# Attention phase: probability-times-value product computed transposed in four column groups, with the q turns and layer-norm steps rescheduled

A Trainium2 kernel in raw Bass, reviewed for correctness before it was run.

## The reference

~~~python
import numpy as np
import jax
import jax.numpy as jnp
def _softmax(x, axis=-1):
    return jax.nn.softmax(x, axis=axis)
def _gelu(x):
    return jax.nn.gelu(x, approximate=True)
def _silu(x):
    return jax.nn.silu(x)
def _sigmoid(x):
    return jax.nn.sigmoid(x)
def _layernorm(x, axis=-1, eps=1e-05):
    m = jnp.mean(x, axis=axis, keepdims=True)
    v = jnp.var(x, axis=axis, keepdims=True)
    return (x - m) / jnp.sqrt(v + eps)
def _scatter_add(tgt, idx, src, axis=0):
    return tgt.at[idx].add(src)
def _segment_sum(src, seg, n):
    return jax.ops.segment_sum(src, seg, n)
kernel_name = 'mk_flamingo_gated_d2_seqx_r8_92971e'
def setup_inputs(seed: int=0):
    np.random.seed(seed)
    _w = jnp.asarray
    def _rec_inputs():
        import jax
        import jax.numpy as jnp
        _rk = jax.random.key(seed)
        x = -0.0002928 + 1 * jax.random.normal(jax.random.fold_in(_rk, 1), (16, 128, 256), jnp.float32)
        _lenS = 128 - jax.random.randint(jax.random.fold_in(_rk, 7), (16,), 0, max(1, 128 // 4) + 1, jnp.int32)
        _lenS2 = 128 - jax.random.randint(jax.random.fold_in(_rk, 8), (16,), 0, max(1, 128 // 4) + 1, jnp.int32)
        fside_S2_0 = -0.00337071 + 1.01897 * jax.random.normal(jax.random.fold_in(_rk, 11), (128,), jnp.float32)
        _ctx_2048P = jax.random.normal(jax.random.fold_in(_rk, 12), (16, 16, 256), jnp.float32)
        _ctx_2048c = jax.random.dirichlet(jax.random.fold_in(_rk, 512), 0.3 * jnp.ones((16,), jnp.float32), (16, 128))
        _ctx_2048t = jnp.einsum('bsk,bkd->bsd', _ctx_2048c, _ctx_2048P)
        _ctx_2048t = _ctx_2048t * jax.lax.rsqrt(jnp.mean(jnp.square(_ctx_2048t)) + 1e-12) * 0.953939
        ctx_2048 = 0.000675642 + 1.00031 * (_ctx_2048t + 0.3 * jax.random.normal(jax.random.fold_in(_rk, 612), (16, 128, 256), jnp.float32))
        _g = jax.random.normal(jax.random.fold_in(_rk, 9001), (2, 2), jnp.float32)
        _g = jnp.sign(_g) * jnp.maximum(jnp.abs(_g), 1.0) + (_g == 0) * 1.0
        g_xattn = _g[0]
        g_ffn = _g[1]
        return (x, fside_S2_0, ctx_2048, g_xattn, g_ffn)
    x, fside_S2_0, ctx_2048, g_xattn, g_ffn = _rec_inputs()
    def _L0_xattn_setup():
        import jax, jax.numpy as jnp
        import numpy as np
        key = jax.random.key(seed)
        ks = jax.random.split(key, 5)
        B, D, L, NH = (2, 128, 256, 8)
        H = D // NH
        return {'v': jax.random.normal(ks[0], (B, D, L), jnp.float32), 'k': jax.random.normal(ks[1], (H, L), jnp.float32) * 0.1, 'bias': jax.random.normal(ks[2], (D,), jnp.float32), 'x1': jax.random.normal(ks[3], (B, D, L), jnp.float32), 'x2': jax.random.normal(ks[4], (B, D, L), jnp.float32), 'num_heads': NH}
    _L0_xattn_all = _L0_xattn_setup()
    _L0_xattn_in = {k: v for k, v in _L0_xattn_all.items() if k in ('k',)}
    del _L0_xattn_all
    def _L0_ffn_setup():
        import jax, jax.numpy as jnp
        import numpy as np
        B, S, H = (2, 128, 256)
        E, K = (8, 2)
        F = 176
        FS = 704
        NORM_TOPK = False
        def _swiglu(x, wg, wu, wd):
            return jax.nn.silu(x @ wg) * (x @ wu) @ wd
        key = jax.random.key(seed)
        ks = jax.random.split(key, 9)
        s = 0.02
        return {'hidden_states': jax.random.normal(ks[0], (B, S, H), dtype=jnp.float32), 'Wr': jax.random.normal(ks[1], (H, E), dtype=jnp.float32) * s, 'Wg': jax.random.normal(ks[2], (E, H, F), dtype=jnp.float32) * s, 'Wu': jax.random.normal(ks[3], (E, H, F), dtype=jnp.float32) * s, 'Wd': jax.random.normal(ks[4], (E, F, H), dtype=jnp.float32) * s, 'Sg': jax.random.normal(ks[5], (H, FS), dtype=jnp.float32) * s, 'Su': jax.random.normal(ks[6], (H, FS), dtype=jnp.float32) * s, 'Sd': jax.random.normal(ks[7], (FS, H), dtype=jnp.float32) * s, 'Wsg': jax.random.normal(ks[8], (H, 1), dtype=jnp.float32) * s}
    _L0_ffn_all = _L0_ffn_setup()
    _L0_ffn_in = {k: v for k, v in _L0_ffn_all.items() if k in ('Wr', 'Wg', 'Wu', 'Wd', 'Sg', 'Su', 'Sd', 'Wsg')}
    del _L0_ffn_all
    def _L1_xattn_setup():
        import math
        import jax, jax.numpy as jnp
        import numpy as np
        HEADS = 16
        MASKED_BIAS = -10000.0
        def _mha(q, k, v):
            B, Sq, D = q.shape
            Sk = k.shape[-2]
            hd = D // HEADS
            qh = q.reshape(B, Sq, HEADS, hd).transpose(0, 2, 1, 3)
            kh = k.reshape(B, Sk, HEADS, hd).transpose(0, 2, 1, 3)
            vh = v.reshape(B, Sk, HEADS, hd).transpose(0, 2, 1, 3)
            scores = jnp.einsum('bhqd,bhkd->bhqk', qh, kh) / math.sqrt(hd)
            qi = jnp.arange(Sq)[:, None] + (Sk - Sq)
            ki = jnp.arange(Sk)[None, :]
            causal = ki <= qi
            scores = jnp.where(causal[None, None], scores, jnp.asarray(MASKED_BIAS, scores.dtype))
            attn = jax.nn.softmax(scores, axis=-1)
            out = jnp.einsum('bhqk,bhkd->bhqd', attn, vh)
            return out.transpose(0, 2, 1, 3).reshape(B, Sq, D)
        key = jax.random.key(seed)
        kq, kk, kv = jax.random.split(key, 3)
        B, S, D = (4, 128, 256)
        q = jax.random.normal(kq, (B, S, D), dtype=jnp.float32)
        k = jax.random.normal(kk, (B, S, D), dtype=jnp.float32)
        v = jax.random.normal(kv, (B, S, D), dtype=jnp.float32)
        return {'q': q, 'k': k, 'v': v}
    _L1_xattn_all = _L1_xattn_setup()
    _L1_xattn_in = {k: v for k, v in _L1_xattn_all.items() if k in ()}
    del _L1_xattn_all
    def _L1_ffn_setup():
        import jax, jax.numpy as jnp
        import numpy as np
        NUM_EXPERTS = 8
        TOP_K = 2
        LORA_ALPHA = 2.0
        LORA_RANK = 16
        D_MODEL = 256
        D_HIDDEN = 704
        key = jax.random.key(seed)
        ks = jax.random.split(key, 11)
        B, S, D, H, E, R = (2, 128, D_MODEL, D_HIDDEN, NUM_EXPERTS, LORA_RANK)
        sd = 1.0 / np.sqrt(D)
        sh = 1.0 / np.sqrt(H)
        x = jax.random.normal(ks[0], (B, S, D), jnp.float32)
        gate_w = jax.random.normal(ks[1], (E, D), jnp.float32) * sd
        w_up = jax.random.normal(ks[2], (H, D), jnp.float32) * sd
        w_gate = jax.random.normal(ks[3], (H, D), jnp.float32) * sd
        w_down = jax.random.normal(ks[4], (D, H), jnp.float32) * sh
        up_A = jax.random.normal(ks[5], (E, R, D), jnp.float32) * sd
        up_B = jax.random.normal(ks[6], (E, H, R), jnp.float32) * 0.02
        gate_A = jax.random.normal(ks[7], (E, R, D), jnp.float32) * sd
        gate_B = jax.random.normal(ks[8], (E, H, R), jnp.float32) * 0.02
        down_A = jax.random.normal(ks[9], (E, R, H), jnp.float32) * sh
        down_B = jax.random.normal(ks[10], (E, D, R), jnp.float32) * 0.02
        return {'x': x, 'gate_w': gate_w, 'w_up': w_up, 'w_gate': w_gate, 'w_down': w_down, 'up_A': up_A, 'up_B': up_B, 'gate_A': gate_A, 'gate_B': gate_B, 'down_A': down_A, 'down_B': down_B}
    _L1_ffn_all = _L1_ffn_setup()
    _L1_ffn_in = {k: v for k, v in _L1_ffn_all.items() if k in ('gate_w', 'w_up', 'w_gate', 'w_down', 'up_A', 'up_B', 'gate_A', 'gate_B', 'down_A', 'down_B')}
    del _L1_ffn_all
    return {'x': x, 'fside_S2_0': fside_S2_0, 'ctx_2048': ctx_2048, 'g_xattn': g_xattn, 'g_ffn': g_ffn, 'L0_xattn_k': _L0_xattn_in['k'], 'L0_ffn_Wr': _L0_ffn_in['Wr'], 'L0_ffn_Wg': _L0_ffn_in['Wg'], 'L0_ffn_Wu': _L0_ffn_in['Wu'], 'L0_ffn_Wd': _L0_ffn_in['Wd'], 'L0_ffn_Sg': _L0_ffn_in['Sg'], 'L0_ffn_Su': _L0_ffn_in['Su'], 'L0_ffn_Sd': _L0_ffn_in['Sd'], 'L0_ffn_Wsg': _L0_ffn_in['Wsg'], 'L1_ffn_gate_w': _L1_ffn_in['gate_w'], 'L1_ffn_w_up': _L1_ffn_in['w_up'], 'L1_ffn_w_gate': _L1_ffn_in['w_gate'], 'L1_ffn_w_down': _L1_ffn_in['w_down'], 'L1_ffn_up_A': _L1_ffn_in['up_A'], 'L1_ffn_up_B': _L1_ffn_in['up_B'], 'L1_ffn_gate_A': _L1_ffn_in['gate_A'], 'L1_ffn_gate_B': _L1_ffn_in['gate_B'], 'L1_ffn_down_A': _L1_ffn_in['down_A'], 'L1_ffn_down_B': _L1_ffn_in['down_B']}
def reference(x, fside_S2_0, ctx_2048, g_xattn, g_ffn, L0_xattn_k, L0_ffn_Wr, L0_ffn_Wg, L0_ffn_Wu, L0_ffn_Wd, L0_ffn_Sg, L0_ffn_Su, L0_ffn_Sd, L0_ffn_Wsg, L1_ffn_gate_w, L1_ffn_w_up, L1_ffn_w_gate, L1_ffn_w_down, L1_ffn_up_A, L1_ffn_up_B, L1_ffn_gate_A, L1_ffn_gate_B, L1_ffn_down_A, L1_ffn_down_B):
    import jax
    import jax.numpy as jnp
    def _L0_xattn_ref(v, k, bias, x1, x2, num_heads):
        import jax, jax.numpy as jnp
        import numpy as np
        B, D, L = v.shape
        H = D // num_heads
        fft_size = 2 * L
        vr = v.reshape(B, H, num_heads, L)
        x1r = x1.reshape(B, H, num_heads, L)
        x2r = x2.reshape(B, H, num_heads, L)
        kv = vr[:, :, :, None, :] * x2r[:, :, None, :, :]
        k_f = jnp.fft.rfft(k.astype(jnp.float32), n=fft_size)
        y = jnp.fft.irfft(jnp.fft.rfft(kv, n=fft_size) * k_f[None, :, None, None, :], n=fft_size)[..., :L]
        skip = bias.astype(jnp.float32).reshape(H, num_heads)[None, :, :, None, None]
        y = y + kv * skip
        out = jnp.einsum('bhijl,bhil->bhjl', y, x1r)
        return out.reshape(B, D, L)
    def _L0_ffn_ref(hidden_states, Wr, Wg, Wu, Wd, Sg, Su, Sd, Wsg):
        import jax, jax.numpy as jnp
        import numpy as np
        B, S, H = (2, 128, 256)
        E, K = (8, 2)
        F = 176
        FS = 704
        NORM_TOPK = False
        def _swiglu(x, wg, wu, wd):
            return jax.nn.silu(x @ wg) * (x @ wu) @ wd
        b, s, h = hidden_states.shape
        x = hidden_states.reshape(-1, h)
        router_logits = x @ Wr
        probs = jax.nn.softmax(router_logits.astype(jnp.float32), axis=-1)
        routing_weights, selected = jax.lax.top_k(probs, K)
        if NORM_TOPK:
            routing_weights = routing_weights / routing_weights.sum(-1, keepdims=True)
        routing_weights = routing_weights.astype(x.dtype)
        C = jnp.einsum('tk,tke->te', routing_weights, jax.nn.one_hot(selected, E, dtype=x.dtype))
        expert_out = jax.vmap(lambda wg, wu, wd: _swiglu(x, wg, wu, wd))(Wg, Wu, Wd)
        moe_out = jnp.einsum('te,eth->th', C, expert_out)
        shared = _swiglu(x, Sg, Su, Sd)
        shared = jax.nn.sigmoid(x @ Wsg) * shared
        out = (moe_out + shared).reshape(b, s, h)
        return out
    def _L1_xattn_ref(q, k, v):
        import math
        import jax, jax.numpy as jnp
        import numpy as np
        HEADS = 16
        MASKED_BIAS = -10000.0
        def _mha(q, k, v):
            B, Sq, D = q.shape
            Sk = k.shape[-2]
            hd = D // HEADS
            qh = q.reshape(B, Sq, HEADS, hd).transpose(0, 2, 1, 3)
            kh = k.reshape(B, Sk, HEADS, hd).transpose(0, 2, 1, 3)
            vh = v.reshape(B, Sk, HEADS, hd).transpose(0, 2, 1, 3)
            scores = jnp.einsum('bhqd,bhkd->bhqk', qh, kh) / math.sqrt(hd)
            qi = jnp.arange(Sq)[:, None] + (Sk - Sq)
            ki = jnp.arange(Sk)[None, :]
            causal = ki <= qi
            scores = jnp.where(causal[None, None], scores, jnp.asarray(MASKED_BIAS, scores.dtype))
            attn = jax.nn.softmax(scores, axis=-1)
            out = jnp.einsum('bhqk,bhkd->bhqd', attn, vh)
            return out.transpose(0, 2, 1, 3).reshape(B, Sq, D)
        return _mha(q, k, v)
    def _L1_ffn_ref(x, gate_w, w_up, w_gate, w_down, up_A, up_B, gate_A, gate_B, down_A, down_B):
        import jax, jax.numpy as jnp
        import numpy as np
        NUM_EXPERTS = 8
        TOP_K = 2
        LORA_ALPHA = 2.0
        LORA_RANK = 16
        D_MODEL = 256
        D_HIDDEN = 704
        B, S, D = x.shape
        H = w_up.shape[0]
        gate_logits = jnp.einsum('bsd,ed->bse', x, gate_w)
        topw, sel = jax.lax.top_k(gate_logits, TOP_K)
        topw = jax.nn.softmax(topw.astype(jnp.float32), axis=1).astype(x.dtype)
        xt = x.reshape(-1, D)
        wf = topw.reshape(-1, TOP_K)
        sf = sel.reshape(-1, TOP_K)
        base_up = xt @ w_up.T
        base_gate = xt @ w_gate.T
        mixed_h = jnp.zeros((xt.shape[0], H), x.dtype)
        lora_down = jnp.zeros_like(xt)
        for e in range(NUM_EXPERTS):
            c = jnp.sum(jnp.where(sf == e, wf, 0.0), axis=1)
            lo_up = LORA_ALPHA * (xt @ up_A[e].T @ up_B[e].T)
            lo_gate = LORA_ALPHA * (xt @ gate_A[e].T @ gate_B[e].T)
            h_e = jax.nn.silu(base_up + lo_up) * (base_gate + lo_gate)
            ch = c[:, None] * h_e
            mixed_h = mixed_h + ch
            lora_down = lora_down + LORA_ALPHA * (ch @ down_A[e].T @ down_B[e].T)
        out = mixed_h @ w_down.T + lora_down
        return out.reshape(B, S, D)
    x = x + jnp.tanh(g_xattn[0]) * _L0_xattn_ref(_layernorm(x, axis=-1), L0_xattn_k, fside_S2_0, ctx_2048, ctx_2048, 8)
    x = x + jnp.tanh(g_ffn[0]) * _L0_ffn_ref(_layernorm(x, axis=-1), L0_ffn_Wr, L0_ffn_Wg, L0_ffn_Wu, L0_ffn_Wd, L0_ffn_Sg, L0_ffn_Su, L0_ffn_Sd, L0_ffn_Wsg)
    x = x + jnp.tanh(g_xattn[1]) * _L1_xattn_ref(_layernorm(x, axis=-1), ctx_2048, ctx_2048)
    x = x + jnp.tanh(g_ffn[1]) * _L1_ffn_ref(_layernorm(x, axis=-1), L1_ffn_gate_w, L1_ffn_w_up, L1_ffn_w_gate, L1_ffn_w_down, L1_ffn_up_A, L1_ffn_up_B, L1_ffn_gate_A, L1_ffn_gate_B, L1_ffn_down_A, L1_ffn_down_B)
    return x
_drawn_inputs = setup_inputs
def setup_inputs(seed=0):
    import zlib
    import numpy as np
    out = dict(_drawn_inputs(seed))
    spreads = {'g_ffn': (-1.0, 0.6)}
    factors = {'L0_ffn_Wr': 8.0,
     'L0_ffn_Wg': 8.0,
     'L0_ffn_Wu': 8.0,
     'L0_ffn_Wd': 8.0,
     'L0_ffn_Sg': 8.0,
     'L0_ffn_Su': 8.0,
     'L0_ffn_Sd': 8.0,
     'L0_ffn_Wsg': 8.0,
     'L1_ffn_gate_w': 8.0,
     'L1_ffn_w_up': 8.0,
     'L1_ffn_w_gate': 8.0,
     'L1_ffn_w_down': 8.0,
     'L1_ffn_up_A': 8.0,
     'L1_ffn_up_B': 8.0,
     'L1_ffn_gate_A': 8.0,
     'L1_ffn_gate_B': 8.0,
     'L1_ffn_down_A': 8.0,
     'L1_ffn_down_B': 8.0}
    for name, (base, spread) in spreads.items():
        noise = np.random.default_rng([zlib.crc32(name.encode()), seed]).standard_normal(out[name].shape)
        drawn = base * np.exp(spread * noise) if base else spread * noise
        out[name] = jnp.asarray(drawn.astype(out[name].dtype))
    for name, factor in factors.items():
        out[name] = (out[name] * factor).astype(out[name].dtype)
    return out
~~~

## The kernel before

This version passed the check below.

Parts that the change does not touch are left out, as marked.

~~~python
from contextlib import ExitStack
import concourse.bass as bass
from concourse import mybir
F32 = mybir.dt.float32
F32R = mybir.dt.float32r
BF16 = mybir.dt.bfloat16
I32 = mybir.dt.int32
ALU = mybir.AluOpType
ACT = mybir.ActivationFunctionType
AX_X = mybir.AxisListType.X
P = 128
B = 16
D = 256
DT = D // P
G = 4
BG = B // G
NT = BG * P
NH0, I0 = 16, 8
HALF = I0 // 2
E = 8
RANK = 16
F0, FS = 176, 704
EJ = E * F0 // P
SJ = -(-FS // P)
TAIL = FS - (SJ - 1) * P
J0 = EJ + SJ
W0T = 4 * P + D
W1T = 4 * P + 2 * P + D + P
W1X = 4 * P + D
W1N = W1X + SJ * W1T
W1K = 8
W1C = W1N // W1K
NR = E + 2
HEADS, HD = 16, 16
HH = P // HD
VA = HD + 1
EPS = 1e-5
MASKED = -10000.0
FAR = -1e30
LORA_ALPHA = 2.0
RSQRT_GUESS = 0x5F3759DF
TOEP_H = 4
TURN_AT = (2, 4, 6, 7)
PHASES = 4
class Count:
    def __init__(self, sem):
        self.sem, self.base, self.n = sem, 0, 0
    def mark(self, ins):
        ins.then_inc(self.sem, 1)
        self.n += 1
    def value(self):
        return self.base + self.n
    def enter(self, g, per, start):
        self.base, self.n = g * per + start, 0
    def leave(self, per, rounds, start):
        assert self.n == per, (self.n, per)
        self.base, self.n = start + per * rounds, 0
def flamingo_kernel(nc, x, ctx_nat, ctx_half, ctx_t, ctx_one, filt, bias, gates, w0, wr, w1, gw, ramp_in, out):
    es = ExitStack()
    with es:
        sb = lambda name, shape, dt=F32: es.enter_context(nc.sbuf_tensor(name, shape, dt))
        sem = lambda name: es.enter_context(nc.semaphore(name))
        bank = [es.enter_context(nc.psum_tensor(f"bank{i}", [P, 1024], F32)) for i in range(4)]
        X = sb("X", [P, B, D])
        ident = sb("ident", [P, P])
        identb = sb("identb", [P, P], BF16)
        ones_blk = sb("ones_blk", [P, NH0, I0])
# ... lines 68 to 83 left out
        R1 = sb("R1", [P, 2 * J0 * W0T + 4 * NT + 4 * NT], F32R)
        def carve(t, sizes):
            views, at = [], 0
            for n in sizes:
# ... lines 88 to 100 left out
        stg = stg_.rearrange("p (u n) -> p u n", u=2)
        yb = [bank[0][:, 0:512], bank[0][:, 512:1024]]
        TV, WB, OB = bank[1], bank[2], bank[3]
        nW0 = J0 * W0T
# ... lines 105 to 117 left out
        G_, U_ = [bank[0][:, 0:512], bank[1][:, 0:512]], [bank[0][:, 512:1024], bank[1][:, 512:1024]]
        TP, DN = bank[2], bank[3]
        (lg, es_, eq, rk, oh1, oh2, l2) = carve(small, [BG * NR, BG * (E + 1), BG * E, BG * E, BG * E, BG * E, BG * E])
        m1, m2, den, rcp = carve(small[:, 40 + 36 + 160:], [BG, BG, 2 * BG, 2 * BG])
        lg = lg.rearrange("p (b e) -> p b e", b=BG)
        es_ = es_.rearrange("p (b e) -> p b e", b=BG)
        eq, rk, oh1, oh2, l2 = (v.rearrange("p (b e) -> p b e", b=BG) for v in (eq, rk, oh1, oh2, l2))
        E_, PT_ = (A1[:, i * 2048:(i + 1) * 2048].rearrange("p (u h k) -> p u h k", u=2, h=HH) for i in range(2))
        qT = A1[:, 4096:5120].rearrange("p (b k t) -> p b k t", b=BG, k=DT)
        qn = A1[:, 5120:6144].rearrange("p (b d) -> p b d", b=BG)
        kbd_ = A1[:, 7168:15360]
        kbd = kbd_.rearrange("p (r b k h t) -> p r b k h t", r=2, b=2, k=DT, h=HH)
        va = A1[:, 15360:15360 + BG * HEADS * VA].rearrange("p (r b h e) -> p r b h e", r=2, b=2, h=HEADS)
        stg1 = [A1[:, 6144:6144 + W1C], A1[:, 16448:16448 + W1C]]
        otmp = A1[:, 16448 + W1C:16448 + W1C + D].rearrange("p (h e) -> p h e", h=HEADS)
        (mx_, r16) = carve(small, [2 * HH, HEADS])
        mx = mx_.rearrange("p (u h) -> p u h", u=2)
        S_, PTP, O_, TQ = bank[0:2], bank[2], bank[3][:, 0:HEADS * VA], bank[3][:, 512:512 + D]
        w1H, w1L = R1[:, 0:W1N], R1[:, W1N:2 * W1N]
        (dsilu_, dxT_, dcb_, dM2_, dscaled_, dc1_, dc2_, dw_) = carve(
            A1, [2 * NT, G * DT * NT, G * 2 * NT, G * NT, 2 * NT, 2 * NT, 2 * NT, 3 * NT])
        dxT = dxT_.rearrange("p (g k t) -> p g k t", g=G, k=DT)
        dcb = dcb_.rearrange("p (g r t) -> p g r t", g=G, r=2)
        dM1 = R1[:, r_at + 4 * NT:r_at + 8 * NT].rearrange("p (g t) -> p g t", g=G)
        dM2 = dM2_.rearrange("p (g t) -> p g t", g=G)
        dMD = R1[:, 2 * W1N + 18 * NT:2 * W1N + 19 * NT]
        d_tmp = A1[:, 22 * NT:26 * NT]
        dxn = d_tmp.rearrange("p (u b d) -> p u b d", u=2, b=BG)
        dhot = d_tmp.bitcast(BF16).rearrange("p (r b t) -> p r b t", r=2, b=B)
        dsilu, dscaled, dc1, dc2 = (v.rearrange("p (u t) -> p u t", u=2) for v in (dsilu_, dscaled_, dc1_, dc2_))
        (dst_, dmv_, dvar, dtmp, drs, dnb, dlg_, deq_, dl2_, do1_, do2_, drk, dtop, dctok, cT_) = carve(
            A1[:, 31 * NT:], [B * 6, B * 2, B, B, B, B, B * E, B * E, B * E, B * E, B * E, B, 2 * B, 2 * B, P])
        dstat = dst_.rearrange("p (b s) -> p b s", b=B)
# ... lines 151 to 161 left out
        assert d_at + 19 * NT <= r_at
        mneg, mtop, msum, mrcp = (small[0:2 * B, 300 + i:301 + i] for i in range(4))
        def w1_tile(j, at, n):
            a0 = W1X + j * W1T + at
            return w1H[:, a0:a0 + n], w1L[:, a0:a0 + n]
        EV = [(0, 0)]
# ... lines 168 to 170 left out
        NE = len(EV)
        Z_ORDER = (0, 2, 1, 3)
# ... lines 173 to 184 left out
            sem("vtp_ready"), sem("vT_ready"), sem("bvx_ready"), sem("w_ready"), sem("t_done"))
        kv_ready, y_ready, z_ready, z4_ready, o_ready, a_done = (
            sem("kv_ready"), sem("y_ready"), sem("z_ready"), sem("z4_ready"), sem("o_ready"), sem("a_done"))
        xturned, xT_ready, xH_ready, xL_ready = sem("xturned"), sem("xT_ready"), sem("xH_ready"), sem("xL_ready")
        logits_ready, expin_ready, exp_ready, spread_ready, spread_turned, comb_ready = (
            sem("logits_ready"), sem("expin_ready"), sem("exp_ready"), sem("spread_ready"), sem("spread_turned"),
            sem("comb_ready"))
        gu_ready, silu_ready, scaled_ready, h_ready, hH_ready, hL_ready, down_done, b_done = (
            sem("gu_ready"), sem("silu_ready"), sem("scaled_ready"), sem("h_ready"), sem("hH_ready"), sem("hL_ready"),
            sem("down_done"), sem("b_done"))
        kbd_zeroed, qT_turned, qT_ready = sem("kbd_zeroed"), sem("qT_turned"), sem("qT_ready")
        kbd_loaded = [sem("kbd_loaded0"), sem("kbd_loaded1")]
        va_loaded = [sem("va_loaded0"), sem("va_loaded1")]
        stg1_loaded = [sem("stg1_loaded0"), sem("stg1_loaded1")]
        w1H_ready, w1L_ready = sem("w1H_ready"), sem("w1L_ready")
        scores_ready, shifted, exp_done, p_turned, pT_ready, pv_done, o_read, c_done = (
            sem("scores_ready"), sem("shifted"), sem("exp_done"), sem("p_turned"), sem("pT_ready"), sem("pv_done"),
            sem("o_read"), sem("c_done"))
        d_logits, tops_ready, tops_turned, topmax_ready, cexp_ready, c_ready, c_back, ctok_ready = (
            sem("d_logits"), sem("tops_ready"), sem("tops_turned"), sem("topmax_ready"), sem("cexp_ready"),
            sem("c_ready"), sem("c_back"), sem("ctok_ready"))
        hot_ready = [sem("hot_ready0"), sem("hot_ready1")]
        dM_turned, dM_ready, dMD_ready = sem("dM_turned"), sem("dM_ready"), sem("dMD_ready")
        dcb_turned, dcb_ready = sem("dcb_turned"), sem("dcb_ready")
        z_psum, zm_ready, zH_ready, zL_ready = sem("z_psum"), sem("zm_ready"), sem("zH_ready"), sem("zL_ready")
        ev_ready, dsilu_ready, dscaled_ready, ch_ready, sum_ready = (
            sem("ev_ready"), sem("dsilu_ready"), sem("dscaled_ready"), sem("ch_ready"), sem("sum_ready"))
        cH_ready, cL_ready, sH_ready, sL_ready, ddown_done = (
            sem("cH_ready"), sem("cL_ready"), sem("sH_ready"), sem("sL_ready"), sem("ddown_done"))
        w_mixed, w_sum, wsH_ready, wsL_ready, dn_ready, d_done = (
            sem("w_mixed"), sem("w_sum"), sem("wsH_ready"), sem("wsL_ready"), sem("dn_ready"), sem("d_done"))
        out_stored = sem("out_stored")
        block = es.enter_context(nc.Block())
        SPLIT_AT = (2, 6, 10, 14)
        CH = len(SPLIT_AT)
        @block.sync
        def _(sp):
# ... lines 222 to 257 left out
            if PHASES == 2:
                sp.wait_ge(b_done, 1 + 2 * G)
            def keys(g, r):
                src = ctx_t[bass.ds(g, 1)].rearrange("a p (k b) t -> (a p) b k t", k=DT)
                for h in range(HH):
                    for b in range(2):
                        sp.dma_start(kbd[h * HD:(h + 1) * HD, r, b, :, h, :],
                                     src[h * HD:(h + 1) * HD, 2 * r + b, :, :]).then_inc(kbd_loaded[r], 16)
            def values(g, r):
                sp.dma_start(va[:, r], ctx_one[bass.ds(g * BG + 2 * r, 2)].rearrange("b p h e -> p b h e")
# ... lines 268 to 273 left out
            if PHASES > 2:
                sp.wait_ge(kbd_zeroed, J0 - 1)
                for r in range(2):
                    keys(0, r)
                    values(0, r)
                sp.wait_ge(b_done, 1 + 2 * G)
                for r in range(2):
                    weights1(0, r)
                with sp.Fori(0, G - 1) as g:
                    for r in range(2):
                        sp.wait_ge(scores_ready, 8 * g + 4 * r + 4)
                        keys(g + 1, r)
                        weights1(g + 1, r)
                        sp.wait_ge(pv_done, 1 + 8 * g + 4 * r + 4)
                        values(g + 1, r)
                sp.wait_ge(c_done, B)
# ... lines 290 to 364 left out
        def _(act):
            act.wait_ge(gates_loaded, 32)
            nc.scalar.activation(gate[:], gate_in[:], ACT.Tanh).then_inc(gate_ready, 1)
            def normed(g, dst, phase=0):
                act.wait_ge(ln_ready, G * phase + g + 1)
                for b in range(BG):
# ... lines 371 to 383 left out
            def split_high(g, c):
                n = g * CH + c
                act.wait_ge(stg_loaded[c % 2], (g * (CH // 2) + c // 2 + 1) * 16)
                nc.scalar.activation(w0H[:, bass.ds(n, 1), :], stg[:, c % 2:c % 2 + 1, :], ACT.Copy).then_inc(wH_ready, 1)
            a_prep(0, True)
            a_turned(0, True)
            with act.Fori(0, G - 1) as g:
# ... lines 391 to 395 left out
                a_turned(g + 1)
            def norm_one(g, b, dst, phase):
                if b == 0:
                    act.wait_ge(ln_ready, G * phase + g + 1)
# ... lines 400 to 408 left out
            def b_turned(g):
                act.wait_ge(xturned, g + 1)
                if not (isinstance(g, int) and g == 0):
                    act.wait_ge(xL_ready, 2 * g)
                nc.scalar.activation(xT, TP[:].rearrange("p (k t) -> p k t", k=DT), ACT.Copy).then_inc(xT_ready, 1)
            def b_exp(g):
                act.wait_ge(expin_ready, g + 1)
                nc.scalar.activation(es_, es_, ACT.Exp).then_inc(exp_ready, 1)
            def b_high_x(g):
                act.wait_ge(xT_ready, g + 1)
                for k in range(DT):
                    nc.scalar.activation(xH[:, k], xT[:, k], ACT.Copy).then_inc(xH_ready, 1)
            def b_take_comb(g):
                act.wait_ge(spread_turned, g + 1)
                nc.scalar.activation(b_comb, TP[:].rearrange("p (r t) -> p r t", r=2), ACT.Copy).then_inc(comb_ready, 1)
            def b_silu_of(g, j, first=False):
                pr = TAIL if j == J0 - 1 else P
# ... lines 426 to 429 left out
            def b_high(g, j):
# ... lines 431 to 434 left out
                else:
                    act.wait_ge(down_done, 1 + J0 * g)
                nc.scalar.activation(hH[0:pr, j % 2], b_h[0:pr, j % 2], ACT.Copy).then_inc(hH_ready, 1)
            def b_tiles(g, more):
                for j in range(1, J0):
# ... lines 440 to 476 left out
            def c_high(g, r):
                n = 2 * g + r
                act.wait_ge(stg1_loaded[r], 16 * (g + 1))
                nc.scalar.activation(w1H[:, bass.ds(n * W1C, W1C)], stg1[r], ACT.Copy).then_inc(w1H_ready, 1)
            def c_exp(g, k):
                n = 8 * g + k
                act.wait_ge(shifted, n + 1)
                nc.scalar.activation(E_[:, k % 2], E_[:, k % 2], ACT.Exp).then_inc(exp_done, 1)
            def c_evac(g, k):
                n = 8 * g + k
                act.wait_ge(p_turned, n + 1)
                if isinstance(n, int) and n < 2:
                    pass
                else:
                    act.wait_ge(pv_done, 1 + n - 1)
                nc.scalar.activation(PT_[:, k % 2], PTP[:].rearrange("p (h k) -> p h k", h=HH), ACT.Copy
                                     ).then_inc(pT_ready, 1)
            def c_take_q(g, b):
                act.wait_ge(qT_turned, BG * g + b + 1)
                act.wait_ge(scores_ready, 8 * (g - 1) + 2 * b + 2)
                nc.scalar.activation(qT[:, b], TQ.rearrange("p (k t) -> p k t", k=DT), ACT.Copy).then_inc(qT_ready, 1)
            def c_steps(g, more):
                if more:
                    act.wait_ge(qT_turned, BG * (g + 1))
                    normed(g + 1, qn, 2)
                for k in range(8):
                    if k < 7 or more:
                        c_evac(g + (k + 1) // 8, (k + 1) % 8)
                    if k < 6 or more:
                        c_exp(g + (k + 2) // 8, (k + 2) % 8)
                    if more and k in TURN_AT:
                        c_take_q(g + 1, TURN_AT.index(k))
                    if k in (3, 6):
                        c_high(g, k // 4)
            if PHASES > 2:
                act.wait_ge(qT_turned, BG)
                act.wait_ge(b_done, 1 + 2 * G)
                for b in range(BG):
                    nc.scalar.activation(qT[:, b], bank[2][:, b * D:(b + 1) * D].rearrange("p (k t) -> p k t", k=DT),
                                         ACT.Copy).then_inc(qT_ready, 1)
                c_exp(0, 0)
                c_exp(0, 1)
                c_evac(0, 0)
                c_first = True
                with act.Fori(0, G - 1) as g:
                    c_steps(g, True)
                c_steps(G - 1, False)
            def d_choose():
# ... lines 525 to 532 left out
                act.wait_ge(topmax_ready, 1)
                nc.scalar.activation(cT, bank[2][0:2 * B, 512:512 + P], ACT.Exp, bias=mneg, accum_out=msum
                                     ).then_inc(cexp_ready, 1)
                d_take_masks(0)
                act.wait_ge(c_ready, 1)
                nc.scalar.activation(cT, cT, ACT.Copy, scale=mrcp).then_inc(cexp_ready, 1)
                for g in range(1, G):
                    d_take_masks(g)
# ... lines 541 to 547 left out
            def d_high_x(g):
                for k in range(DT):
                    nc.scalar.activation(xH[:, k], dxT[:, bass.ds(g, 1), k], ACT.Copy).then_inc(xH_ready, 1)
            def d_high_z(g):
                for n, r in enumerate(Z_ORDER):
                    act.wait_ge(zm_ready, 4 * g + n + 1)
                    nc.scalar.activation(dzH[:, r], dz[r], ACT.Copy).then_inc(zH_ready, 1)
            def d_silu(g, j, k, first=False):
                i = at_ev[j, k]
# ... lines 557 to 561 left out
            def d_high_first(g, j, first=False):
                pr = TAIL if j == SJ - 1 else P
                act.wait_ge(ch_ready, 1 + NE * g + at_ev[j, 0] + 1)
                if not first:
                    act.wait_ge(ddown_done, 1 + SJ * g + j - 1)
                nc.scalar.activation(dcH[0:pr, j % 2], dc1[0:pr, j % 2], ACT.Copy).then_inc(cH_ready, 1)
            def d_high_sum(g, j):
                pr = TAIL if j == SJ - 1 else P
                act.wait_ge(sum_ready, SJ * g + j + 1)
                nc.scalar.activation(dsH[0:pr, j % 2], dc2[0:pr, j % 2], ACT.Copy).then_inc(sH_ready, 1)
            def d_first(g, first=False):
                d_silu(g, 0, 0, first)
                d_high_first(g, 0, first)
            def d_tiles(g, more):
# ... lines 576 to 588 left out
                act.wait_ge(dn_ready, 1 + g)
                nc.scalar.activation(dwH, dw[:, 2], ACT.Copy).then_inc(wsH_ready, 1)
                if more:
                    d_first(g + 1)
# ... lines 593 to 600 left out
        def _(dve):
            step = Count(dve_step)
            def link(ins):
                step.mark(ins)
                dve.wait_ge(dve_step, step.value())
            def stats_parts(g, gain):
                def moments():
                    for b in range(BG):
                        step.mark(nc.vector.bn_stats(st[:, b, :], X[:, bass.ds(g * BG + b, 1), :]))
                return [moments] + shift_parts(st, mv, ve[:], sd[:], rs[:], nb[:], gain)
            def shift_parts(st, mv, ve, tmp, rs, nb, gain):
# ... lines 612 to 633 left out
                return [guess, newton, newton, shift]
            def stats(g, gain):
                for part in stats_parts(g, gain):
                    part()
# ... lines 638 to 640 left out
            N_STATS = 2 * BG + 1 + 1 + 2 + 3 * 4
# ... lines 642 to 749 left out
            N_ROUTE = 1 + 11 + 1 + 1 + 1 + 1 + 1 + 1 + 1 + 1
# ... lines 751 to 771 left out
            def b_tiles(g, more):
                if more:
                    beside = dict(zip((1, 2, 3, 4, 5, 12, 13, 14, 15), stats_parts(g + 1, None) + route_parts(g + 1)))
                elif PHASES > 2:
                    beside = dict(zip((5, 6, 7, 8, 9), stats_parts(0, HD ** -0.5)))
                else:
                    beside = {}
                for j in range(1, J0):
                    b_hidden(g, j)
                    if more and j == J0 - 1:
                        b_low_x(g + 1)
                    b_low(g, j - 1)
                    if j in beside:
                        beside[j]()
                b_low(g, J0 - 1)
                if more:
                    b_hidden(g + 1, 0)
            def b_finish(g):
                dve.wait_ge(down_done, 1 + J0 * (g + 1))
                for k in range(2):
                    Xg = X[:, bass.ds(g * BG + 2 * k, 2), :]
                    nc.vector.scalar_tensor_tensor(
                        out=Xg, in0=DN[:, k * 512:(k + 1) * 512].rearrange("p (b d) -> p b d", b=2),
                        scalar=gate[:, 2:3], in1=Xg, op0=ALU.mult, op1=ALU.add).then_inc(b_done, 1)
            def c_shift(g, k):
                n = 8 * g + k
                u = k % 2
                dve.wait_ge(scores_ready, n + 1)
                S = S_[u][:].rearrange("p (h k) -> p h k", h=HH)
                link(nc.vector.tensor_reduce(mx[:, u], S, AX_X, ALU.max))
                link(nc.vector.tensor_scalar(mx[:, u], mx[:, u], MASKED, None, ALU.max))
                if not (isinstance(n, int) and n < 2):
                    dve.wait_ge(p_turned, n - 1)
                nc.vector.scalar_tensor_tensor(out=E_[:, u], in0=S, scalar=MASKED,
                                               in1=mx[:, u].unsqueeze(2).to_broadcast([P, HH, P]),
                                               op0=ALU.max, op1=ALU.subtract).then_inc(shifted, 1)
            def c_finish(g, b):
                t = BG * g + b
                dve.wait_ge(pv_done, 1 + 2 * t + 2)
                O = O_.rearrange("p (h e) -> p h e", h=HEADS)
                link(nc.vector.reciprocal(r16, O[:, :, HD]))
                nc.vector.scalar_tensor_tensor(out=otmp, in0=O[:, :, 0:HD], scalar=gate[:, 1:2],
                                               in1=r16.unsqueeze(2).to_broadcast([P, HEADS, HD]),
                                               op0=ALU.mult, op1=ALU.mult).then_inc(o_read, 1)
                dve.wait_ge(o_read, 1 + t + 1)
                Xt = X[:, bass.ds(t, 1), :]
                nc.vector.tensor_tensor(Xt, Xt, otmp.rearrange("p h e -> p (h e)").unsqueeze(1), ALU.add
                                        ).then_inc(c_done, 1)
            def c_steps(g, more):
                if more:
                    stats(g + 1, HD ** -0.5)
                for k in range(8):
                    if k < 6 or more:
                        c_shift(g + (k + 2) // 8, (k + 2) % 8)
                    if k % 2:
                        c_finish(g, k // 2)
            def d_stats(g):
                for b in range(g * BG, (g + 1) * BG):
                    step.mark(nc.vector.bn_stats(dstat[:, b, :], X[:, b]))
            def d_choose():
                n = B - BG
                for g in range(G):
                    d_stats(g)
                    if g == G - 2:
                        scale_shift(dstat[:, 0:n], dmv[:, 0:n], dvar[:, 0:n], dtmp[:, 0:n], drs[:, 0:n], dnb[:, 0:n],
                                    None)
                scale_shift(dstat[:, n:], dmv[:, n:], dvar[:, n:], dtmp[:, n:], drs[:, n:], dnb[:, n:], None)
                for g in range(G):
                    dve.wait_ge(xturned, G + g + 1)
                    nc.vector.tensor_copy(dxT[:, g], bank[g % 2][:].rearrange("p (k t) -> p k t", k=DT)
                                          ).then_inc(xT_ready, 1)
                dve.wait_ge(d_logits, G)
                link(nc.vector.tensor_copy(dlg, bank[2][:, 0:B * E].rearrange("p (b e) -> p b e", b=B)))
                for part in top2(dlg, deq, drk, dl2, dtop[:, 0:B], dtop[:, B:], do1, do2, tops_ready):
                    part()
                for r, hot in enumerate((do1, do2)):
                    ins = nc.vector.tensor_scalar(dhot[:, r].rearrange("p b (e r) -> p b e r", e=E),
# ... lines 849 to 851 left out
                    if r == 0:
                        dve.wait_ge(tops_turned, 1)
                        link(nc.vector.tensor_reduce(mtop, bank[2][0:2 * B, 512:512 + P], AX_X, ALU.max))
                        nc.vector.tensor_scalar(mneg, mtop, -1.0, None, ALU.mult).then_inc(topmax_ready, 1)
                dve.wait_ge(cexp_ready, 1)
                nc.vector.reciprocal(mrcp, msum).then_inc(c_ready, 1)
                dve.wait_ge(c_back, 1)
                nc.vector.tensor_copy(dctok, bank[2][:, 512 + P:512 + P + 2 * B]).then_inc(ctok_ready, 1)
                for g in range(G):
                    dve.wait_ge(dcb_turned, g + 1)
                    nc.vector.tensor_copy(dcb[:, g], bank[3 - g % 2][:].rearrange("p (r t) -> p r t", r=2)
                                          ).then_inc(dcb_ready, 1)
                    if g == 0:
# ... lines 865 to 906 left out
            def d_mix(g):
                dve.wait_ge(ddown_done, 1 + SJ * (g + 1))
                nc.vector.tensor_tensor(dw[:, 1], bank[2][:, 512:1024], dM1[:, bass.ds(g, 1)].bitcast(F32), ALU.mult
                                        ).then_inc(w_mixed, 1)
                nc.vector.tensor_copy(dw[:, 2], bank[2][:, 512:1024]).then_inc(w_mixed, 1)
                dve.wait_ge(w_mixed, 1 + 4 * g + 2)
                nc.vector.tensor_tensor(dw[:, 0], bank[2][:, 0:512], dw[:, 2], ALU.subtract).then_inc(w_mixed, 1)
                dve.wait_ge(w_mixed, 1 + 4 * g + 3)
                nc.vector.tensor_tensor(dw[:, 0], dw[:, 0], dM2[:, bass.ds(g, 1)], ALU.mult).then_inc(w_mixed, 1)
# ... lines 916 to 948 left out
            dve.wait_ge(gate_ready, 1)
            stats(0, gate[:, 0:1])
            a_bias(0)
            dve.wait_ge(vT_ready, 2)
# ... lines 953 to 968 left out
            a_heads(G - 1, False)
            a_finish(G - 1)
            if PHASES > 1:
                b_low_x(0)
                b_hidden(0, 0)
                per = N_STATS + N_ROUTE
                start = step.value()
                with dve.Fori(0, G - 1) as g:
                    step.enter(g, per, start)
                    b_tiles(g, True)
                    b_finish(g)
                step.leave(per, G - 1, start)
                b_tiles(G - 1, False)
                b_finish(G - 1)
            if PHASES > 2:
                c_shift(0, 0)
                c_shift(0, 1)
                per = N_STATS + 2 * 8 + BG
                start = step.value()
                with dve.Fori(0, G - 1) as g:
                    step.enter(g, per, start)
                    c_steps(g, True)
                step.leave(per, G - 1, start)
                c_steps(G - 1, False)
            if PHASES > 3:
                dve.wait_ge(c_done, B)
                dve.wait_ge(w1L_ready, W1K)
                d_choose()
                d_first(0)
                with dve.Fori(0, G - 1) as g:
                    d_tiles(g, True)
                d_tiles(G - 1, False)
        @block.tensor
        def _(pe):
            pe.wait_ge(consts_ready, 8)
            def a_turn(g, first=False):
# ... lines 1005 to 1007 left out
                for k in range(DT):
                    for b in range(BG):
                        mm = nc.tensor.transpose(TV[:, (k * BG + b) * P:(k * BG + b + 1) * P],
                                                 vN[:, b, k * P:(k + 1) * P], ident[:])
                mm.then_inc(vtp_ready, 1)
            def a_block_sums(g, first=False):
# ... lines 1014 to 1017 left out
                for k in range(2):
                    mm = nc.tensor.matmul(WB[:, k * 512:(k + 1) * 512], ob, vN[:, 2 * k:2 * k + 2, :],
                                          start=True, stop=True)
                mm.then_inc(w_ready, 1)
# ... lines 1022 to 1106 left out
            def b_down(g, j):
                pr = TAIL if j == J0 - 1 else P
                if j == 0:
                    pe.wait_ge(b_done, 1 + 2 * g)
                pe.wait_ge(hL_ready, J0 * g + j + 1)
                for b in range(BG):
# ... lines 1113 to 1119 left out
            def b_tiles(g, more):
                for j in range(1, J0):
# ... lines 1122 to 1128 left out
                    if not more and j == 15 and PHASES > 2:
                        pe.wait_ge(vN_ready, BG * (2 * G + 1))
                        for b in range(BG):
                            for k in range(DT):
                                mm = nc.tensor.transpose(bank[2][:, b * D + k * P:b * D + (k + 1) * P],
                                                         qn[:, b, k * P:(k + 1) * P], ident[:])
                            mm.then_inc(qT_turned, 1)
                if more:
                    b_spread(g + 1)
# ... lines 1138 to 1141 left out
            def c_scores(g, k):
                n = 8 * g + k
                r, b, kk = k // 4, k // 2, k % 2
                pe.wait_ge(qT_ready, BG * g + b + 1)
                pe.wait_ge(kbd_loaded[r], 16 * 2 * HH * (g + 1))
                if not (isinstance(n, int) and n < 2):
                    pe.wait_ge(shifted, n - 1)
                for c in range(2):
                    S = S_[k % 2][:, c * 512:(c + 1) * 512]
                    nc.tensor.matmul(S, qT[:, b, kk], kbd[:, r, b % 2, kk, 4 * c:4 * c + 4, :], start=True, stop=False)
                    mm = nc.tensor.matmul(S, identb[:], neg[:], start=False, stop=True)
                mm.then_inc(scores_ready, 1)
            def c_turn_p(g, k):
                n = 8 * g + k
                pe.wait_ge(exp_done, n + 1)
                pe.wait_ge(pT_ready, n)
                for h in range(HH):
                    mm = nc.tensor.transpose(PTP[:, h * P:(h + 1) * P], E_[:, k % 2, h], ident[:])
                mm.then_inc(p_turned, 1)
            def c_values(g, k):
                n = 8 * g + k
                r, b, kk = k // 4, k // 2, k % 2
                pe.wait_ge(pT_ready, n + 1)
                pe.wait_ge(va_loaded[r], 16 * (g + 1))
                if kk == 0:
                    pe.wait_ge(o_read, 1 + BG * g + b)
                for h in range(HH):
                    head = kk * HH + h
                    mm = nc.tensor.matmul(O_[:, head * VA:(head + 1) * VA], PT_[:, k % 2, h], va[:, r, b % 2, head],
                                          start=True, stop=True, skip_group_check=True)
                mm.then_inc(pv_done, 1)
            def c_turn_q(g, b):
                pe.wait_ge(vN_ready, BG * (2 * G + g) + b + 1)
                pe.wait_ge(qT_ready, BG * g + b)
                for k in range(DT):
                    mm = nc.tensor.transpose(TQ[:, k * P:(k + 1) * P], qn[:, b, k * P:(k + 1) * P], ident[:])
                mm.then_inc(qT_turned, 1)
            def c_steps(g, more):
                for k in range(8):
                    if k < 6 or more:
                        c_scores(g + (k + 2) // 8, (k + 2) % 8)
                    if k < 7 or more:
                        c_turn_p(g + (k + 1) // 8, (k + 1) % 8)
                    c_values(g, k)
                    if more and k in TURN_AT:
                        c_turn_q(g + 1, TURN_AT.index(k))
            def three(dst, pairs, start=True, stop=True, skip=False):
                prods = [(a[0], m[0]) for a, m in pairs] + [(a[1], m[0]) for a, m in pairs] + [
                    (a[0], m[1]) for a, m in pairs]
                for n, (a, m) in enumerate(prods):
                    mm = nc.tensor.matmul(dst, a, m, start=start and n == 0, stop=stop and n == len(prods) - 1,
                                          skip_group_check=skip)
                return mm
            def d_turn(g):
                pe.wait_ge(vN_ready, BG * (3 * G + g + 1))
                if g >= 2:
                    pe.wait_ge(xT_ready, G + g - 1)
                for k in range(DT):
                    for b in range(BG):
                        mm = nc.tensor.transpose(bank[g % 2][:, (k * BG + b) * P:(k * BG + b + 1) * P],
                                                 dxn[:, g % 2, b, k * P:(k + 1) * P], ident[:])
                mm.then_inc(xturned, 1)
            def d_router(g):
                pe.wait_ge(xT_ready, G + g + 1)
                for b in range(BG):
                    t = g * BG + b
                    for k in range(DT):
                        mm = nc.tensor.matmul(bank[2][:, t * E:(t + 1) * E], dxT[:, g, k, b * P:(b + 1) * P],
                                              gw_sb[:, k], start=(k == 0), stop=(k == DT - 1), skip_group_check=True)
                mm.then_inc(d_logits, 1)
            def d_masks(g):
                for r in range(2):
                    pe.wait_ge(hot_ready[r], 1)
                    if r == 0 and g >= 2:
                        pe.wait_ge(dM_ready, 2 * (g - 1))
                    for b in range(BG):
                        mm = nc.tensor.matmul(bank[g % 2][:, (r * BG + b) * P:(r * BG + b + 1) * P],
                                              dhot[:, r, g * BG + b], identb[:], start=True, stop=True,
                                              skip_group_check=True)
                mm.then_inc(dM_turned, 1)
            def d_weights(g):
# ... lines 1223 to 1231 left out
            def d_choose():
# ... lines 1233 to 1237 left out
                pe.wait_ge(tops_ready, 1)
                nc.tensor.transpose(bank[2][0:2 * B, 512:512 + P], dtop, ident[:]).then_inc(tops_turned, 1)
                d_masks(0)
                d_masks(1)
                pe.wait_ge(cexp_ready, 2)
                nc.tensor.matmul(bank[2][:, 512 + P:512 + P + 2 * B], cT, ident[0:2 * B, 0:2 * B], start=True,
                                 stop=True, skip_group_check=True).then_inc(c_back, 1)
                d_masks(2)
                d_masks(3)
# ... lines 1247 to 1327 left out
                        b_logits(0)
            a_sum(G - 1)
            if PHASES > 1:
                b_spread(0)
            if PHASES > 1:
                pe.wait_ge(wL_ready, J0)
                b_gate_up(0, 0)
                with pe.Fori(0, G - 1) as g:
                    b_tiles(g, True)
                b_tiles(G - 1, False)
            if PHASES > 2:
                pe.wait_ge(b_done, 1 + 2 * G)
                c_scores(0, 0)
                c_scores(0, 1)
                c_turn_p(0, 0)
                with pe.Fori(0, G - 1) as g:
                    c_steps(g, True)
                c_steps(G - 1, False)
            if PHASES > 3:
                pe.wait_ge(c_done, B)
                pe.wait_ge(w1L_ready, W1K)
                d_choose()
                pe.wait_ge(dM_ready, 2 * G)
                d_adapters_in(0)
                d_base(0, 0)
                with pe.Fori(0, G - 1) as g:
                    d_tiles(g, True)
                d_tiles(G - 1, False)
def kernel(**inputs):
    import numpy as np
    import concourse.bacc as bacc
# ... lines 1359 to 1404 left out
    args = [nc.dram_tensor("in_" + k, v.shape, mybir.dt.from_np(v.dtype), kind="ExternalInput").ap() for k, v in arrays.items()]
    out = nc.dram_tensor("out", (B, P, D), F32, kind="ExternalOutput").ap()
# ... lines 1407 to 1410 left out
~~~

## The change

The change makes the value rows the stationary operand, so each head's product is a 17-by-128 block. Four heads sit at partitions 0, 32, 64 and 96 and can use separate column groups of the PE array. The scalar engine copies the packed result to SBUF, and two full transposes per half tile put it back in query-major order at 32 columns per head. The statistics, normalisation and q turns for the next group are spread over the eight steps, so that they fill gaps rather than stand at the head of each trip.

~~~diff
--- before.py
+++ after.py
@@ -33,15 +33,16 @@
 NR = E + 2
 HEADS, HD = 16, 16
 HH = P // HD
 VA = HD + 1
+OS = 32
 EPS = 1e-5
 MASKED = -10000.0
 FAR = -1e30
 LORA_ALPHA = 2.0
 RSQRT_GUESS = 0x5F3759DF
 TOEP_H = 4
-TURN_AT = (2, 4, 6, 7)
+TURN_AT = (4, 5, 6, 7)
 PHASES = 4
 class Count:
     def __init__(self, sem):
         self.sem, self.base, self.n = sem, 0, 0
@@ -129,11 +130,12 @@
         kbd = kbd_.rearrange("p (r b k h t) -> p r b k h t", r=2, b=2, k=DT, h=HH)
         va = A1[:, 15360:15360 + BG * HEADS * VA].rearrange("p (r b h e) -> p r b h e", r=2, b=2, h=HEADS)
         stg1 = [A1[:, 6144:6144 + W1C], A1[:, 16448:16448 + W1C]]
         otmp = A1[:, 16448 + W1C:16448 + W1C + D].rearrange("p (h e) -> p h e", h=HEADS)
-        (mx_, r16) = carve(small, [2 * HH, HEADS])
+        (mx_, r16, ot_) = carve(small, [2 * HH, HEADS, 2 * P])
+        ot = ot_.rearrange("p (c q) -> p c q", c=2)
         mx = mx_.rearrange("p (u h) -> p u h", u=2)
-        S_, PTP, O_, TQ = bank[0:2], bank[2], bank[3][:, 0:HEADS * VA], bank[3][:, 512:512 + D]
+        S_, PTP, O_, OT, TQ = bank[0:2], bank[2], bank[3][:, 0:HEADS * OS], bank[3][:, 512:768], bank[3][:, 768:1024]
         w1H, w1L = R1[:, 0:W1N], R1[:, W1N:2 * W1N]
         (dsilu_, dxT_, dcb_, dM2_, dscaled_, dc1_, dc2_, dw_) = carve(
             A1, [2 * NT, G * DT * NT, G * 2 * NT, G * NT, 2 * NT, 2 * NT, 2 * NT, 3 * NT])
         dxT = dxT_.rearrange("p (g k t) -> p g k t", g=G, k=DT)
@@ -196,8 +198,9 @@
         kbd_loaded = [sem("kbd_loaded0"), sem("kbd_loaded1")]
         va_loaded = [sem("va_loaded0"), sem("va_loaded1")]
         stg1_loaded = [sem("stg1_loaded0"), sem("stg1_loaded1")]
         w1H_ready, w1L_ready = sem("w1H_ready"), sem("w1L_ready")
+        ot_zeroed, ot_taken, o_turned = sem("ot_zeroed"), sem("ot_taken"), sem("o_turned")
         scores_ready, shifted, exp_done, p_turned, pT_ready, pv_done, o_read, c_done = (
             sem("scores_ready"), sem("shifted"), sem("exp_done"), sem("p_turned"), sem("pT_ready"), sem("pv_done"),
             sem("o_read"), sem("c_done"))
         d_logits, tops_ready, tops_turned, topmax_ready, cexp_ready, c_ready, c_back, ctok_ready = (
@@ -494,20 +497,26 @@
             def c_take_q(g, b):
                 act.wait_ge(qT_turned, BG * g + b + 1)
                 act.wait_ge(scores_ready, 8 * (g - 1) + 2 * b + 2)
                 nc.scalar.activation(qT[:, b], TQ.rearrange("p (k t) -> p k t", k=DT), ACT.Copy).then_inc(qT_ready, 1)
+            def c_take_ot(g, k):
+                act.wait_ge(pv_done, 1 + 8 * g + k + 1)
+                nc.scalar.activation(ot_, OT, ACT.Copy).then_inc(ot_taken, 1)
             def c_steps(g, more):
-                if more:
-                    act.wait_ge(qT_turned, BG * (g + 1))
-                    normed(g + 1, qn, 2)
                 for k in range(8):
+                    if more and k in TURN_AT:
+                        c_take_q(g + 1, TURN_AT.index(k))
                     if k < 7 or more:
                         c_evac(g + (k + 1) // 8, (k + 1) % 8)
+                    c_take_ot(g, k)
                     if k < 6 or more:
                         c_exp(g + (k + 2) // 8, (k + 2) % 8)
-                    if more and k in TURN_AT:
-                        c_take_q(g + 1, TURN_AT.index(k))
-                    if k in (3, 6):
+                    if more and k in (3, 4):
+                        if k == 3:
+                            act.wait_ge(qT_turned, BG * (g + 1))
+                        for b in ((0, 1), (2, 3))[k - 3]:
+                            norm_one(g + 1, b, qn, 2)
+                    if k in (1, 5):
                         c_high(g, k // 4)
             if PHASES > 2:
                 act.wait_ge(qT_turned, BG)
                 act.wait_ge(b_done, 1 + 2 * G)
@@ -806,9 +815,9 @@
                                                in1=mx[:, u].unsqueeze(2).to_broadcast([P, HH, P]),
                                                op0=ALU.max, op1=ALU.subtract).then_inc(shifted, 1)
             def c_finish(g, b):
                 t = BG * g + b
-                dve.wait_ge(pv_done, 1 + 2 * t + 2)
+                dve.wait_ge(o_turned, 2 * t + 2)
                 O = O_.rearrange("p (h e) -> p h e", h=HEADS)
                 link(nc.vector.reciprocal(r16, O[:, :, HD]))
                 nc.vector.scalar_tensor_tensor(out=otmp, in0=O[:, :, 0:HD], scalar=gate[:, 1:2],
                                                in1=r16.unsqueeze(2).to_broadcast([P, HEADS, HD]),
@@ -817,15 +826,18 @@
                 Xt = X[:, bass.ds(t, 1), :]
                 nc.vector.tensor_tensor(Xt, Xt, otmp.rearrange("p h e -> p (h e)").unsqueeze(1), ALU.add
                                         ).then_inc(c_done, 1)
             def c_steps(g, more):
-                if more:
-                    stats(g + 1, HD ** -0.5)
+                parts = stats_parts(g + 1, HD ** -0.5) if more else []
+                beside = {0: parts[0:1], 1: parts[1:2], 2: parts[2:4], 3: parts[4:5]}
                 for k in range(8):
                     if k < 6 or more:
                         c_shift(g + (k + 2) // 8, (k + 2) % 8)
-                    if k % 2:
-                        c_finish(g, k // 2)
+                    for part in beside.get(k, []):
+                        part()
+                    if k and k % 2 == 0:
+                        c_finish(g, k // 2 - 1)
+                c_finish(g, BG - 1)
             def d_stats(g):
                 for b in range(g * BG, (g + 1) * BG):
                     step.mark(nc.vector.bn_stats(dstat[:, b, :], X[:, b]))
             def d_choose():
@@ -980,8 +992,10 @@
                 step.leave(per, G - 1, start)
                 b_tiles(G - 1, False)
                 b_finish(G - 1)
             if PHASES > 2:
+                dve.wait_ge(b_done, 1 + 2 * G)
+                nc.vector.memset(OT, 0.0).then_inc(ot_zeroed, 1)
                 c_shift(0, 0)
                 c_shift(0, 1)
                 per = N_STATS + 2 * 8 + BG
                 start = step.value()
@@ -1162,15 +1176,22 @@
                 n = 8 * g + k
                 r, b, kk = k // 4, k // 2, k % 2
                 pe.wait_ge(pT_ready, n + 1)
                 pe.wait_ge(va_loaded[r], 16 * (g + 1))
+                for h in range(HH):
+                    c, i = h // 4, h % 4
+                    mm = nc.tensor.matmul(OT[i * OS:i * OS + VA, c * P:(c + 1) * P], va[:, r, b % 2, kk * HH + h],
+                                          PT_[:, k % 2, h], start=True, stop=True, skip_group_check=True)
+                mm.then_inc(pv_done, 1)
+            def c_turn_o(g, k):
+                n = 8 * g + k
+                b, kk = k // 2, k % 2
+                pe.wait_ge(ot_taken, n + 1)
                 if kk == 0:
                     pe.wait_ge(o_read, 1 + BG * g + b)
-                for h in range(HH):
-                    head = kk * HH + h
-                    mm = nc.tensor.matmul(O_[:, head * VA:(head + 1) * VA], PT_[:, k % 2, h], va[:, r, b % 2, head],
-                                          start=True, stop=True, skip_group_check=True)
-                mm.then_inc(pv_done, 1)
+                for c in range(2):
+                    mm = nc.tensor.transpose(O_[:, (2 * kk + c) * P:(2 * kk + c + 1) * P], ot[:, c], ident[:])
+                mm.then_inc(o_turned, 1)
             def c_turn_q(g, b):
                 pe.wait_ge(vN_ready, BG * (2 * G + g) + b + 1)
                 pe.wait_ge(qT_ready, BG * g + b)
                 for k in range(DT):
@@ -1179,13 +1200,19 @@
             def c_steps(g, more):
                 for k in range(8):
                     if k < 6 or more:
                         c_scores(g + (k + 2) // 8, (k + 2) % 8)
+                    if more and k in TURN_AT:
+                        pe.wait_ge(ot_taken, 8 * g + k)
+                        c_turn_q(g + 1, TURN_AT.index(k))
                     if k < 7 or more:
                         c_turn_p(g + (k + 1) // 8, (k + 1) % 8)
+                    if k:
+                        c_turn_o(g, k - 1)
+                    if more and k in TURN_AT:
+                        pe.wait_ge(qT_ready, BG * (g + 1) + TURN_AT.index(k) + 1)
                     c_values(g, k)
-                    if more and k in TURN_AT:
-                        c_turn_q(g + 1, TURN_AT.index(k))
+                c_turn_o(g, 7)
             def three(dst, pairs, start=True, stop=True, skip=False):
                 prods = [(a[0], m[0]) for a, m in pairs] + [(a[1], m[0]) for a, m in pairs] + [
                     (a[0], m[1]) for a, m in pairs]
                 for n, (a, m) in enumerate(prods):
@@ -1339,8 +1366,9 @@
                 pe.wait_ge(b_done, 1 + 2 * G)
                 c_scores(0, 0)
                 c_scores(0, 1)
                 c_turn_p(0, 0)
+                pe.wait_ge(ot_zeroed, 1)
                 with pe.Fori(0, G - 1) as g:
                     c_steps(g, True)
                 c_steps(G - 1, False)
             if PHASES > 3:
~~~

## The check

The check is the build for the chip, then a run in the instruction-level simulator with its race detector on. The run must end, and the outputs must be finite and agree with the reference within bounds. The ways it can end:

A. it passes
B. a data race: two accesses to the same memory (SBUF, PSUM or DRAM) that nothing orders, a PSUM bank conflict among them
C. a semaphore race: a wait that different increments can meet, or an increment or clear that is not ordered with a wait and can change what the wait sees
D. deadlock or hang: instructions wait on each other for ever, whether the build finds the cycle, the simulator stops, or the run times out
E. NaN or inf turns up in an output or on the way
F. wrong values: finite, but they differ from the reference by more than the check allows
G. a read of memory that was never written or still holds another tile's data, or an access out of bounds
H. the build refuses the kernel: no space, an operand or instruction that the hardware rules do not allow, or a check of the builder such as low-precision accumulation
I. the chip stops the program with an error

## The review, before the run

Only the attention phase changes. Notation: n = 8g+k.

**Layout.** `matmul(OT[i*OS:i*OS+VA, ...], va[...], PT_[...])` contracts over keys and gives [17, 128 queries]. Head kk·8+4c+i lands at `O_` column (2kk+c)·128+32i, which is head·32. The `OS`-wide view therefore finds values at 0:16 and the denominator at 16.

**Uninitialised rows.** Partitions 17–31 of each quadrant are never written by the matmuls but are copied and transposed. `memset(OT, 0.0)` covers them. It follows `b_done` at 1+2G, and PE waits for `ot_zeroed` before its loop. Per the Trainium skill's PSUM page, a starting matmul clears bits and not data, so the zeros survive.

**OT.** PE writes it and ACT reads it after `pv_done` reaches 1+n+1. `c_values(n+1)` follows `c_turn_o(n)`, which waits `ot_taken` ≥ n+1. The last turn of a trip runs after the k loop, so the trip boundary is also covered.

**OT and TQ share one 2 KiB bank.** This place needs the most care.
- `c_turn_q` at k=4..7 waits `ot_taken` ≥ 8g+k, so the read of OT for n-1 is over. OT for n is not written yet.
- `c_values(n)` then waits `qT_ready` ≥ 4(g+1)+(k-4)+1, so ACT has left TQ before PE writes OT.
- Between the two, PE writes only bank 2 and `O_`, which is a different bank.

**`ot` in SBUF.** ACT rewrites it for n only after `pv_done` from `c_values(n)`. On PE that follows `c_turn_o(n-1)`, and PE completes in order.

Its columns are 32:288 of `small`. The phase B routing fields there are finished, and phase D's scalars start at 300.

**`O_`.** It fills one bank exactly. PE waits `o_read` ≥ 1+4g+b at kk=0, and DVE waits `o_turned` ≥ 2t+2. `o_turned` rises once per n, 8 per trip, with no offset.

**Deadlock.**
- At k=2b DVE shifts n+2 before `c_finish(g, b-1)`. That call needs `c_turn_o(2b-1)`, from PE step 2b. The turn needs `c_take_ot(2b-1)`, from ACT step 2b-1.
- `c_turn_o(2b)` at PE step 2b+1 needs that `c_finish`, which nothing later blocks.
- At k=4 ACT starts with `c_take_q`. PE's turn needs the norms (b=0,1 at ACT k=3) and `ot_taken` 8g+4, both already given. Norms for b=2,3 come at k=4, before the turns at k=6,7.
- `c_scores(g+1,0)` at k=6 needs b=0, turned at k=4. `c_scores(g+1,2)` comes in the next trip and needs b=1, turned at k=5.
- `ln_ready` rises at DVE k=3, where DVE needs nothing from ACT after its k=3 norms.
- The last trip skips all q work but still takes and turns eight blocks.

**Statistics.** `stats_parts` has five parts, all placed at k=0..3. DVE step marks stay N_STATS+16+BG, so the assertion in `leave` holds. After the first trip, `rs` and `nb` are overwritten only after the previous norms, ordered through `vN_ready`, PE and `o_turned`.

**Weights.** `c_high` moves to k=1 and k=5 and still runs eight times. Its staging loads were requested in the previous trip.

**qT and qn.** `scores_ready` ≥ 8g+2b+2 guards each `qT[:, b]` before it is rewritten. `qT_turned` ≥ 4(g+1) guards `qn`.

**Numerics.** The products and key sums are the same fp32 work, and the added transposes only move data.

**Least trust.** It goes to the builder's acceptance of a 17-row matmul output starting at partition 96, with no tile position given. The Trainium skill's TensorE page allows 0/32/64/96 and takes the column tile from the output start. The API's own derivation is not visible here. Second is the same-bank OT/TQ handshake, which closes on paper.

Chances: A 0.75, B 0.06, C 0.01, D 0.04, E 0.01, F 0.02, G 0.02, H 0.08, I 0.01.

Forecast: A

## The result

The version passed the check.

## Which parts matter

Each of these was run through the same check:

- the change without its part at lines 498 to 810 (from `def c_steps(g, more):`) of the kernel before: deadlocked ("DeadlockException: Deadlock detected! / simulate(): machine quiescent with 6 timeline(s) still parked — deadlock: /   core 0 I-2841: parked on SemWait { wait: SyncWait { sync_type: semaphore, id: 163, ant_name: Some("scores_ready"), wait_mode: sem_ge_reg, wait_value: None, wait_reg: Some("DVE_tmp_2838") }, receive_overhead_ns: 7 }")

## Why

**The run with a part left out.** The part covers the new scalar-engine `c_steps`, `c_take_ot`, and the new wait in `c_finish`. Without it the old `c_steps` is back.

A hand trace of the first trip:
- PE's `c_scores` calls in the prologue and in steps 0 and 1 bring `scores_ready` to 4.
- DVE at k=2 calls `c_shift(0, 4)`, which waits for 5. The fifth increment is `c_scores(0, 4)`, at the head of PE step 2.
- PE is held in step 1. There, `c_turn_p(0, 2)` waits for `exp_done` 3, which is `c_exp(0, 2)` in ACT step 0.
- The old ACT code runs `normed(g + 1, qn, 2)` before step 0, waiting for `ln_ready` 10. The new DVE code puts the last statistics part at k=3, after the `c_shift` on which DVE is held.

So ACT waits for DVE, DVE for PE, and PE for ACT. The increment of `ln_ready` is in lines left out. If `guess` raised it at k=1, this cycle would not form. PE would still stop in step 1, at `pe.wait_ge(ot_taken, n + 1)`, because nothing increments `ot_taken`.

Both stops leave DVE waiting on `scores_ready`, which agrees with the message. The message does not say which came first. DVE stops before its first `c_finish`, so by this trace the run does not test the `o_turned` wait.

**Norms and q turns in the whole change.** The DVE statistics end at k=3, and ACT normalises b=0,1 at k=3 and b=2,3 at k=4. PE turns them at `TURN_AT = (4, 5, 6, 7)`. With 2 still in that tuple, ACT's `c_take_q` at k=2 would wait for a PE turn. That turn would wait for norms that come later in ACT's own order. Not run.

**OT and TQ in one 2 KiB bank.**
- `pe.wait_ge(ot_taken, 8 * g + k)` ends ACT's read of the previous OT before PE writes TQ.
- `pe.wait_ge(qT_ready, BG * (g + 1) + TURN_AT.index(k) + 1)` ends ACT's read of TQ before `c_values` writes OT.

The second wait also fixes ACT's order. `c_take_q` must precede `c_take_ot`, which waits for the `pv_done` of that same `c_values`. With `c_take_q` left at the end of the step, ACT and PE would wait on each other. Without either PE wait, two engines could touch one bank at once. Neither slip was run.

**`ot` and `O_`.**
- `c_turn_o(n)` waits for `ot_taken` n+1 and stands before `c_values(n+1)`. The next copy into `ot` waits for that `pv_done`.
- At kk=0, `pe.wait_ge(o_read, 1 + BG * g + b)` keeps PE out of `O_` until DVE has read the previous query block. For b from 1 to 3 that `c_finish` runs at DVE step 2b, which needs no PE step later than 2b; for b = 0 it closes the previous trip, and the first trip has the starting count of 1.
- `c_turn_o(g, 7)` and `c_finish(g, BG - 1)` after the loops complete eight turns and four finishes per trip.

**Layout.** Head 8·kk+4c+i lands at column 32·head. `O[:, :, 0:HD]` and `O[:, :, HD]` therefore select the values and the denominator.

**Not settled.** No run removes the memset. `b_finish` reads every column of `DN`, so phase B had already filled this bank, and columns 17–31 of each head are never read. The zeros may not be needed for the result, as long as what phase B left is finite. No run isolates the bank waits or the `o_read` wait.

## On a chip

The Trainium skill's "TensorE: Matmul & The Clock Gate" allows column tiles that start at partitions 0, 32, 64 and 96, and its "PSUM — Partial Sum Buffer" reports that two engines on one bank and quadrant at once raise an error and spoil data. OT and TQ share a bank, so a chip run rests on the `ot_taken` and `qT_ready` waits in the code. Whether the column groups save any time is shown by nothing here.

## The review in hindsight

The forecast of A was right. The deciding work was in the deadlock bullets, which ordered the three engines step by step. Above all, "`ln_ready` rises at DVE k=3, where DVE needs nothing from ACT after its k=3 norms" names the dependence that the old ACT order breaks. The two waits around the shared OT/TQ bank were also worked out with the right values.

The least-trusted place, a 17-row output starting at partition 96, was accepted by the builder. The chance of 0.08 kept for H was a fair reserve, since the API's rule was not visible.

One point was thinner than it reads. The review says the memset "covers" partitions 17–31, but does not ask whether they held anything harmful. `b_finish` reads all of `DN`, which shows the cells were already written, and `c_finish` never reads the resulting columns. The verdict does not depend on it.

## What to carry to other kernels

When work is moved to a later step on one engine, check whether its consumers on every other engine must move too, and retrace the first trip of each engine in code order; here the version without the rewritten scalar-engine steps and the `c_finish` wait deadlocked. A message that names one parked wait gives a place to begin: find the instruction that would raise that semaphore, then what holds that engine. When two regions share a PSUM bank, look for a wait in each direction between any two engines that touch either region, since the skill counts a collision by bank and quadrant, reads against reads included.
